# A change to a kernel

A Trainium2 kernel in raw Bass. Each change is traced through the code before it is run; then its result is given, and at the end why.

## The inputs

The reference program's inputs, by name, type and shape:

~~~text
x: float32 [1250, 512]
src: int32 [40000]
dst: int32 [40000]
L0_gnn_Wk: float32 [512, 256]
L0_gnn_bk: float32 [256]
L0_gnn_Wq: float32 [512, 256]
L0_gnn_bq: float32 [256]
L0_gnn_Wv: float32 [512, 256]
L0_gnn_bv: float32 [256]
L0_gnn_Wa: float32 [256, 512]
L0_gnn_ba: float32 [512]
L0_gnn_Wf: float32 [512, 512]
L0_gnn_bf: float32 [512]
L0_mix_Wq: float32 [512, 512]
L0_mix_bq: float32 [512]
L0_mix_Wk: float32 [512, 512]
L0_mix_bk: float32 [512]
L0_mix_Wv: float32 [512, 512]
L0_mix_bv: float32 [512]
L0_mix_Wo: float32 [512, 512]
L0_mix_bo: float32 [512]
L0_ffn_ln1_g: float32 [512]
L0_ffn_ln1_b: float32 [512]
L0_ffn_Wr: float32 [512, 64]
L0_ffn_codebook: float32 [64, 64]
L0_ffn_W1: float32 [64, 512, 256]
L0_ffn_b1: float32 [64, 256]
L0_ffn_W2: float32 [64, 256, 512]
L0_ffn_b2: float32 [64, 512]
L0_ffn_Ws1: float32 [512, 1024]
L0_ffn_bs1: float32 [1024]
L0_ffn_Ws2: float32 [1024, 512]
L0_ffn_bs2: float32 [512]
L0_ffn_ffln_g: float32 [512]
L0_ffn_ffln_b: float32 [512]
L0_ffn_Wf1: float32 [512, 256]
L0_ffn_bf1: float32 [256]
L0_ffn_Wf2: float32 [256, 512]
L0_ffn_bf2: float32 [512]
~~~

## The kernel

This version passes the check below. Parts that the changes do not touch are left out, as marked.

~~~python
from contextlib import ExitStack
import numpy as np
import concourse.bass as bass
from concourse import mybir
F32 = mybir.dt.float32
F32R = mybir.dt.float32r
BF16 = mybir.dt.bfloat16
F16 = mybir.dt.float16
I32 = mybir.dt.int32
U32 = mybir.dt.uint32
ALU = mybir.AluOpType
ACT = mybir.ActivationFunctionType
AX = mybir.AxisListType
N, D, P = 1250, 512, 125
T = N // P
KD = D // 128
# ... lines 17 to 20 left out
E, TOPK, DFF, DSH = 64, 2, 256, 1024
B = 128
RANKS = -(-N // B) * B
U = 4
# ... lines 25 to 27 left out
CHUNKS = [(0, 500), (500, 500), (1000, 250)]
# ... lines 29 to 32 left out
COLS = {}
for _name, _n in (("mbq", 4), ("gbq", 2), ("gbk", 2), ("ba", 4), ("bs1", 8), ("bf1", 2), ("g1", 4),
                  ("b1ln", 4), ("gf", 4), ("bfln", 4), ("eb1", 2 * E)):
    COLS[_name] = (sum(n for _, n in COLS.values()), _n)
NCOLS = sum(n for _, n in COLS.values())
ROWS = {"mbk": 0, "mbv": 1, "mbo": 2, "gbf": 3, "bs2": 4, "bf2": 5, "gbv": 6}
class Turns:
# ... lines 40 to 45 left out
    def bank(self, name, i):
        return self.place[name][i] % RING
    def filled(self, name, i):
        return self.place[name][i] + 1
    def read(self, g):
        return self.who[g], self.who[:g + 1].count(self.who[g])
    def group_read(self, name, i):
        return self.read(self.place[name][i])
TURNS = Turns([
# ... lines 55 to 57 left out
    ("mix_o", ["dve"] * 20),
    ("moT", ["act"] * 10),
    ("mix_wo", ["dve"] * 10),
    ("gnn_qk", ["act"] * 12),
# ... lines 62 to 76 stand in the diff
        eng.wait_ge(sem, value)
def block_kernel(nc, A, out):
    ctx = ExitStack()
    with ctx:
# ... lines 81 to 84 left out
        def sem(name):
            return ctx.enter_context(nc.semaphore(name))
# ... lines 87 to 92 left out
        ident = keep("ident", [128, 128], F32)
        cols = keep("cols", [128, NCOLS], F32)
        rows = keep("rows", [128, len(ROWS), D], F32)
        XR = keep("XR", [P, T, D], F32)
        st = keep("st", [P, T, 6], F32)
        mv = keep("mv", [P, T, 2], F32)
        mv2 = keep("mv2", [P, T, 2], F32)
        rs = keep("rs", [P, T], F32)
        eps = keep("eps", [P, 1], F32)
        Wr_s = keep("Wr_s", [128, KD, E], F32)
        cbT_s = keep("cbT_s", [E, E], F32)
        b2_s = keep("b2_s", [E, D], F32)
# ... lines 105 to 107 left out
        wtop = keep("wtop", [P, T, TOPK], F32)
# ... lines 109 to 164 left out
        tf = ph("tf", [P, 2, D], F32, 30)
        yz = ph("yz", [P, T, D], F32, 102)
        HM = ph("HM", [P, T, D], F32, 20)
        hT = ph("hT", [128, KD, N], F32, 60)
        Ws1_s = ph("Ws1_s", [128, KD, DSH], F32, 80)
        Ws2_s = ph("Ws2_s", [128, DSH // 128, D], F32, 0)
        hsT = ph("hsT", [128, 2, DSH // 128, 250], F32, 96)
        Wf1_s = ph("Wf1_s", [128, KD, DFF], F32, 16)
        Wf2_s = ph("Wf2_s", [128, 2, D], F32, 112)
# ... lines 174 to 180 left out
        combT = ph("combT", [E, N], F32, 54)
# ... lines 182 to 196 left out
        Yt = ph("Yt", [P, 2, TOPK, D], F32, 80)
        fz = ph("fz", [P, 2, D], F32, 88)
        fT = ph("fT", [128, KD, N], F32, 60)
        f1T = ph("f1T", [128, 2, N], F32, 96)
        outS = ph("outS", [P, 2, D], F32, 92)
        ps = ctx.enter_context(nc.psum_tensor("ps", [128, 8 * 512], F32))
        def bank(b, n, p=128, off=0):
            return ps[0:p, b * 512 + off:b * 512 + off + n]
# ... lines 205 to 217 left out
        ws1_in, ws2_in, wf1_in, wf2_in = sem("ws1_in"), sem("ws2_in"), sem("wf1_in"), sem("wf2_in")
        st_in = [sem(f"st_in{i}") for i in range(4)]
        w_in = [sem(f"w_in{u}") for u in range(U)]
        consts = sem("consts")
# ... lines 222 to 227 stand in the diff
        tk_made, ek_made, kf_made = sem("tk_made"), sem("ek_made"), sem("kf_made")
        kv_summed, kvb_made = sem("kv_summed"), sem("kvb_made")
        kv_used = sem("kv_used")
        split_made = sem("split_made")
# ... lines 232 to 244 left out
        y_made, z_made, z_out = sem("y_made"), sem("z_made"), sem("z_out")
# ... lines 246 to 253 left out
        yt_in = [sem(f"yt_in{i}") for i in range(2)]
        yt_used, fz_made = sem("yt_used"), sem("fz_made")
# ... lines 256 to 258 left out
        def col(name, i, n=1, p=128):
            o = COLS[name][0] + i
            return cols[0:p, o:o + n]
        def row(name, n=D):
            return rows[0:P, ROWS[name], 0:n]
        def in_range(group):
            return nc.s_assert_within(group, 0, EC // EG - 1, skip_runtime_bounds_check_because=
                                      "first group + count is at most the number of groups, as made on VectorE")
        @blk.sync
        def _(sp):
# ... lines 269 to 272 left out
            for j, w in enumerate(("mWqT", "mWkT", "mWvT")):
# ... lines 274 to 277 left out
            for j, w in enumerate(("gWq", "gWk", "gWv")):
# ... lines 279 to 281 left out
            sp.dma_start(b2_s[:, :], A["b2"]).then_inc(small_in, 16)
# ... lines 283 to 288 left out
            sp.wait_ge(filled, TURNS.filled("mix_o", 19))
            for j, w in enumerate(("src", "dst")):
# ... lines 291 to 303 left out
            sp.wait_ge(filled, TURNS.filled("gnn_f", 9))
            sp.dma_start(Ws2_s[:, :, :], A["Ws2"].rearrange("(k p) n -> p k n", p=128)).then_inc(ws2_in, 16)
            sp.dma_start(Wf1_s[:, :, :], A["Wf1"].rearrange("(p k) n -> p k n", k=KD)).then_inc(wf1_in, 16)
            sp.dma_start(Ws1_s[:, :, :], A["Ws1"].rearrange("(p k) n -> p k n", k=KD)).then_inc(ws1_in, 16)
# ... lines 308 to 319 left out
            sp.dma_start(Wf2_s[:, :, :], A["Wf2"].rearrange("(p k) n -> p k n", k=2)).then_inc(wf2_in, 16)
# ... lines 321 to 323 left out
            for t in range(T):
                if t >= 2:
                    sp.wait_ge(yt_used, t - 1)
                sp.dma_start(Yt[:, t % 2], y_v[t]).then_inc(yt_in[t % 2], 16)
# ... lines 328 to 334 left out
        def _(gp):
            nc.gpsimd.memset(ident[:, :], 0.0)
            nc.gpsimd.memset(eps[:, :], 1e-5)
# ... lines 338 to 340 left out
            nc.gpsimd.affine_select(out=ident[:, :], in_=ident[:, :], compare_op=ALU.not_equal, fill=1.0,
# ... lines 342 to 344 left out
            for t in range(T):
                gp.wait_ge(xn_made, t + 1)
                nc.gpsimd.tensor_tensor(XR[:, t, :], xs[:, t, :], xn[:, t, :], ALU.add)
            gp.drain()
            for t in range(T):
                nc.gpsimd.tensor_tensor(XR[:, t, :], XR[:, t, :], row("mbo"), ALU.add)
            gp.drain().then_inc(xr_made, 1)
            gp.wait_ge(act_read, TURNS.group_read("xnT", 8)[1])
            gp.wait_ge(dve_read, TURNS.group_read("xnT", 9)[1])
            nc.gpsimd.memset(vt[:, :, :, 128:129], 1.0)
            gp.drain().then_inc(consts, 1)
            gp.wait_ge(filled, TURNS.filled("mix_o", 19))
# ... lines 357 to 379 left out
            for b, (lo_b, n_b) in enumerate(at_range):
# ... lines 381 to 386 left out
            for i in range(4):
                gp.wait_ge(qk_out[i], 32)
            nc.gpsimd.memset(C[:, :, N:NQ], 0.0)
# ... lines 390 to 406 stand in the diff
            nc.gpsimd.memset(ones[:, :], 1.0)
            gp.drain()
            nc.gpsimd.tensor_copy(iotaE[:, :], iotaE_i[:, :])
            nc.gpsimd.affine_select(out=ltri[:, :], in_=ones[:, :], compare_op=ALU.is_gt, fill=0.0,
# ... lines 411 to 416 stand in the diff
                for t in range(T):
                    gp.indirect_dma_start(
                        out=list_d, out_offset=bass.IndirectOffsetOnAxis(ap=posi[:, k, t:t + 1], axis=0),
                        in_=toki[:, k, t:t + 1], in_offset=None).then_inc(list_made, 16)
            gp.wait_ge(list_made, 16 * TOPK * T)
            gp.wait_ge(dve_read, TURNS.group_read("rank", 2)[1])
# ... lines 423 to 426 left out
            def wait_alone(s, value, j=0):
                gp.wait_ge(s, value)
                nc.gpsimd.tensor_tensor(carry[:, j, :], eps[0:1, :], eps[0:1, :], ALU.add)
# ... lines 430 to 485 left out
        def _(v):
            V_ = nc.vector
            def reads(name, i):
                v.wait_ge(filled, TURNS.filled(name, i))
            def stats(src, mvt, tiles):
                for t in tiles:
                    V_.bn_stats(st[:, t, :], src[:, t, :])
                v.drain()
                for t in tiles:
                    V_.bn_aggr(mvt[:, t, :], st[:, t, :])
                v.drain().then_inc(ln_var, 1)
            def inverse_std(count):
                v.wait_ge(ln_std, count)
                V_.reciprocal(rs[:, :], rs[:, :])
                v.drain()
            def normalise(dst, src, mvt, t):
                return V_.tensor_scalar(dst, src, mvt[:, t, 0:1], rs[:, t:t + 1], ALU.subtract, ALU.mult)
# ... lines 503 to 507 left out
            for t in range(T):
                normalise(xn[:, t, :], xs[:, t, :], mv, t).then_inc(xn_made, 1)
            for t in range(1, T, 2):
                reads("xnT", t)
                V_.tensor_copy(xnT[:, :, t * P:t * P + P],
                               bank(TURNS.bank("xnT", t), 4 * P).rearrange("p (k n) -> p k n", k=4)).then_inc(dve_read, 1)
            for m in range(KD):
                for c, (o, n) in enumerate(CHUNKS):
                    i = 3 * m + c
                    v.wait_ge(feat_q, i + 1)
                    V_.scalar_tensor_tensor(qT[:, m, o:o + n], eq[:, i % 2, 0:n], 1.0, rq[:, i % 2, 0:n],
                                            ALU.min, ALU.add).then_inc(qT_made, 1)
# ... lines 520 to 522 left out
            for t in range(T):
                reads("mix_kv", 2 * t)
                V_.tensor_tensor(tk[:, t % 2, :], bank(TURNS.bank("mix_kv", 2 * t), D, P), row("mbk"), ALU.add).then_inc(dve_read, 1)
# ... lines 526 to 530 left out
                V_.tensor_tensor(vt[:, t % 2, :, 0:128], bank(TURNS.bank("mix_kv", 2 * t + 1), D, P).rearrange("p (k n) -> p k n", k=KD),
                                 row("mbv").rearrange("p (k n) -> p k n", k=KD), ALU.add).then_inc(dve_read, 1)
# ... lines 533 to 539 left out
            for p in range(KD):
                src = ps[:, (6 + p // 2) * 512 + (p % 2) * 129:(6 + p // 2) * 512 + (p % 2) * 129 + 129]
# ... lines 542 to 546 left out
            v.wait_ge(xr_made, 1)
            for t in range(T):
# ... lines 549 to 557 left out
                for i in range(2):
                    V_.tensor_tensor(mo[:, t, 256 * i:256 * i + 256].rearrange("p (k h d) -> p k h d", k=2, h=2),
                                     pairs[i][:, :, 0:128].rearrange("p k (h d) -> p k h d", h=2),
                                     zt[:, t % 2, 4 * i:4 * i + 4].rearrange("p (k h) -> p k h", k=2).unsqueeze(3).to_broadcast([P, 2, 2, 64]),
                                     ALU.mult).then_inc(dve_read, 1)
            for t in range(T):
                reads("mix_wo", t)
                V_.tensor_tensor(XR[:, t, :], bank(TURNS.bank("mix_wo", t), D, P), XR[:, t, :], ALU.add).then_inc(dve_read, 1)
# ... lines 566 to 570 left out
            for i in range(4):
                v.wait_ge(act_read, TURNS.group_read("gnn_qk", 3 * i + 2)[1])
# ... lines 573 to 579 left out
            for t in range(T):
                reads("gnn_v", t)
                V_.tensor_tensor(V[:, t, :, 0:3:2, :], bank(TURNS.bank("gnn_v", t), HEADS * DK, P).rearrange("p (h j d) -> p h j d", j=2, d=DK),
                                 row("gbv", HEADS * DK).rearrange("p (h j d) -> p h j d", j=2, d=DK), ALU.add).then_inc(dve_read, 1)
# ... lines 584 to 589 left out
            V_.tensor_tensor(ov[:, 2, :], ov[:, 0, :], ov[:, 1, :], ALU.mult)
            v.drain()
            V_.tensor_tensor(ov[:, 0, :], ov[:, 2, :], gi[:, 0, :], ALU.mult)
            V_.tensor_tensor(ov[:, 1, :], ov[:, 2, :], gi[:, 1, :], ALU.mult)
# ... lines 594 to 598 left out
            V_.tensor_scalar(lo, lo, -1.0, float(EC // EG), ALU.mult, ALU.add)
            v.drain()
            V_.tensor_scalar(lim[:, 4:5], hi, -1.0, None, ALU.add)
# ... lines 602 to 610 left out
            for b, (lo_b, n_b) in enumerate(at_range):
# ... lines 612 to 619 left out
            def keep_heads(i, step):
                if step == 0:
                    v.wait_ge(den_kept, i + 1)
                if step < 4:
                    a, o = step // 2, (step % 2) * (PIECE // 2)
                    V_.reciprocal(rden[:, a, o:o + PIECE // 2], rden[:, a, o:o + PIECE // 2])
# ... lines 626 to 631 left out
                V_.scalar_tensor_tensor(aggT[32 * (h % 4):32 * (h % 4) + 32, h // 4, o:o + HALF].rearrange("p (a n) -> p a n", a=2),
                                        sums_of(i, 96 * j, 32), 0.0, rden[32 * j + 32:32 * j + 64, :, :], ALU.max, ALU.mult)
                if step == 5:
                    v.drain().then_inc(head_kept, 1)
            for n in range(HEADS * 2 * T):
# ... lines 637 to 639 left out
                    v.wait_ge(att_used, n // 2 - 1)
                o = (i % 2) * HALF
                V_.tensor_tensor(att[:, n % 4, :, :], scores_of(n), C[:, s, o:o + HALF].rearrange("p (a n) -> p a n", a=2), ALU.mult).then_inc(att_made, 1)
                if n % 2 and i >= 1 and 1 <= s <= 6:
# ... lines 644 to 665 stand in the diff
                V_.tensor_scalar(prob[:, 5 * i:5 * i + 5, :], bank(TURNS.bank("logit", i), 5 * E, P).rearrange("p (t e) -> p t e", t=5),
                                 1 / 0.7, None, ALU.mult).then_inc(dve_read, 1)
            v.drain()
            V_.tensor_reduce(sm[:, 0, :], prob[:, :, :], axis=AX.X, op=ALU.max)
            v.drain()
            V_.tensor_scalar(sm[:, 0, :], sm[:, 0, :], -1.0, None, ALU.mult)
            v.drain().then_inc(lmax_made, 1)
            v.wait_ge(prob_exp, T)
            V_.reciprocal(sm[:, 1, :], sm[:, 1, :])
            v.drain()
            V_.tensor_tensor(prob[:, :, :], prob[:, :, :], sm[:, 1, :].unsqueeze(2).to_broadcast([P, T, E]), ALU.mult)
# ... lines 677 to 682 left out
            V_.tensor_tensor(sm[:, 2, :].unsqueeze(2), top8[:, :, 0:1], top8[:, :, 1:2], ALU.add)
            v.drain()
            V_.reciprocal(sm[:, 2, :], sm[:, 2, :])
# ... lines 686 to 688 left out
            V_.tensor_tensor(wtop[:, :, :], top8[:, :, 0:TOPK], sm[:, 2, :].unsqueeze(2).to_broadcast([P, T, TOPK]), ALU.mult)
# ... lines 690 to 693 left out
            V_.tensor_tensor(Mb[:, :, :], M1[:, :, :], M2[:, :, :], ALU.add)
            v.drain().then_inc(m_made, 1)
            V_.tensor_tensor(prob[:, :, :], M1[:, :, :], wtop[:, :, 0:1].to_broadcast([P, T, E]), ALU.mult)
            V_.tensor_tensor(tmpr[:, :, :], M2[:, :, :], wtop[:, :, 1:2].to_broadcast([P, T, E]), ALU.mult)
            v.drain()
            V_.tensor_tensor(prob[:, :, :], prob[:, :, :], tmpr[:, :, :], ALU.add)
            v.drain()
            V_.tensor_scalar(prob[:, :, :], prob[:, :, :], 4.0, None, ALU.mult)
            v.drain().then_inc(comb_made, 1)
            for i in range(2):
                reads("rank", i)
                V_.tensor_copy(rankS[:, 5 * i:5 * i + 5, :], bank(TURNS.bank("rank", i), 5 * E, P).rearrange("p (t e) -> p t e", t=5)).then_inc(dve_read, 1)
            reads("rank", 2)
            V_.tensor_reduce(sm[0:1, 5, 0:1], bank(TURNS.bank("rank", 2), E, 1), axis=AX.X, op=ALU.max).then_inc(dve_read, 1)
            v.drain()
            for k, M in ((0, M1), (1, M2)):
                V_.tensor_tensor(tmpr[:, :, :], M[:, :, :], rankS[:, :, :], ALU.mult)
                v.drain()
                V_.tensor_reduce(sm[:, 6 + k, :], tmpr[:, :, :], axis=AX.X, op=ALU.add)
                v.drain()
                V_.scalar_tensor_tensor(posf[:, k, :], sm[:, 6 + k, :], float(E), sm[:, 3 + k, :], ALU.mult, ALU.add)
# ... lines 715 to 717 left out
            V_.tensor_scalar(sm[0:1, 5, 1:2], sm[0:1, 5, 0:1], float(B - 1), None, ALU.add)
            v.drain()
            V_.tensor_copy(rounds[:, :], sm[0:1, 5, 1:2])
            v.drain()
            V_.tensor_single_scalar(rounds[:, :], rounds[:, :], B.bit_length() - 1, ALU.logical_shift_right)
            v.drain().then_inc(round_made, 1)
# ... lines 724 to 732 stand in the diff
                if not isinstance(r, int):
                    v.wait_ge(zg_in[U - 1], 16 * (GROUPS + 1) * r)
                V_.tensor_single_scalar(gat[:, :], lst[:, :], 1, ALU.logical_shift_right)
                v.drain().then_inc(gat_made, 1)
                def group(g, first):
                    for u in range(U):
# ... lines 739 to 741 left out
                        for k in range(KD):
                            i = V_.tensor_scalar(hgT[:, u % 2, k, :], bank(u % 2, B, 128, k * B), col("g1", k), col("b1ln", k), ALU.mult, ALU.add)
                        i.then_inc(tr_read, 1)
                group(0, True)
                with v.Fori(1, GROUPS) as g:
                    group(g, False)
            v.wait_ge(cols_in, 16)
            one_round(0)
# ... lines 750 to 777 stand in the diff
            def reads(name, i):
                a.wait_ge(filled, TURNS.filled(name, i))
            def std(mvt, count):
                a.wait_ge(ln_var, count)
                S_.activation(rs[:, :].unsqueeze(2), mvt[:, :, 1:2], ACT.Sqrt, bias=eps[:, :]).then_inc(ln_std, 1)
            std(mv, 1)
            for t in range(0, T, 2):
                reads("xnT", t)
                S_.copy(xnT[:, :, t * P:t * P + P], bank(TURNS.bank("xnT", t), 4 * P).rearrange("p (k n) -> p k n", k=4)).then_inc(act_read, 1)
            a.wait_ge(cols_in, 16)
            for m in range(KD):
                for c, (o, n) in enumerate(CHUNKS):
                    i = 3 * m + c
                    reads("mix_q", i)
# ... lines 792 to 794 left out
                    S_.activation(eq[:, i % 2, 0:n], b, ACT.Exp, bias=col("mbq", m))
                    S_.activation(rq[:, i % 2, 0:n], b, ACT.Relu, bias=col("mbq", m)).then_inc(act_read, 1)
                    a.drain().then_inc(feat_q, 1)
            a.wait_ge(qT_made, 12)
            for t in range(T):
# ... lines 800 to 802 left out
                S_.activation(ek[:, t % 2, :], tk[:, t % 2, :], ACT.Exp).then_inc(ek_made, 1)
            for t in range(T):
                reads("moT", t)
                S_.copy(moT[:, :, t * P:t * P + P], bank(TURNS.bank("moT", t), 4 * P).rearrange("p (k n) -> p k n", k=4)).then_inc(act_read, 1)
            for i in range(4):
                for c, (o, n) in enumerate(CHUNKS):
                    reads("gnn_qk", 3 * i + c)
                    if i >= 2 and c == 0:
                        a.wait_ge(split_made, i - 1)
                    S_.activation(fqk[:, i % 2, o:o + n], bank(TURNS.bank("gnn_qk", 3 * i + c), n), ACT.Identity,
                                  bias=col("gbq" if i < 2 else "gbk", i % 2)).then_inc(act_read, 1)
            a.wait_ge(filled, TURNS.filled("gnn_v", 9))
            a.wait_ge(range_made, 1)
            at_range = [a.value_load(ranges[b:b + 1, 1:2], min_val=1, max_val=EC // EG) for b in range(T)]
            def keep_counts(b):
                a.wait_ge(c_sum, b + 1)
                S_.copy(C[:, b, 0:N], ps[0:P, (b % 2) * 1536:(b % 2) * 1536 + N]).then_inc(c_kept, 1)
            for b, n_b in enumerate(at_range):
                if b == 0:
                    a.drain().then_inc(dA_used[0], 1)
                with a.Fori(0, n_b) as g:
                    a.drain()
                    a.wait_ge(dA_made[b], g + 1)
                    S_.activation(sqA[:, :, :], dA[:, :, :], ACT.Square).then_inc(dA_used[b], 1)
                    a.drain()
                    for j in range(EG):
                        a.wait_ge(oh_used[b], g * EG + j + 1)
                        S_.activation(ohA[:, j, :], sqA[:, j, :], ACT.Relu, bias=1.0, scale=-1.0).then_inc(ohA_made[b], 1)
# ... lines 831 to 835 left out
            def keep_den(i):
# ... lines 837 to 839 left out
                S_.activation(rden[:, :, :], sums_of(i, 0, 128), ACT.Identity, bias=tiny[:, :]).then_inc(den_kept, 1)
            for n in range(HEADS * 2 * T):
# ... lines 842 to 844 left out
                S_.activation(b, b, ACT.Exp, scale=float(DK) ** -0.5).then_inc(s_exp, 1)
                if s == 1 and n % 2 == 0 and i >= 1:
                    keep_den(i - 1)
            keep_den(HEADS - 1)
            for m in range(KD):
                for c, (o, n) in enumerate(CHUNKS):
# ... lines 851 to 859 stand in the diff
                                      bias=col("b1ln", k), scale=col("g1", k))
                i.then_inc(act_read, 1)
            for c, (o, n) in enumerate(CHUNKS):
                reads("rT", c)
                S_.copy(rTs[:, o:o + n], bank(TURNS.bank("rT", c), n, E)).then_inc(act_read, 1)
# ... lines 865 to 882 stand in the diff
                n = E * r + U * g + u
                a.wait_ge(h_done, n + 1)
                at_least(a, e_done, n - 1)
                for m in range(2):
                    i = S_.activation(ehT[:, u % 2, m, :], bank(2 + u % 2, B, 128, m * B), ACT.Silu,
                                      bias=cols[:, bass.ds(COLS["eb1"][0] + m + 2 * (U * g + u), 1)])
                i.then_inc(h_read, 1)
            def result(r, g, u):
# ... lines 891 to 893 left out
                S_.copy(eo[:, u, :], bank(4 + u % 2, D)).then_inc(e_read, 1)
            def one_round(r):
                def group(g, first):
                    for u in range(U):
                        hidden(r, g, u)
# ... lines 899 to 905 left out
                    group(g, False)
                result(r, GROUPS - 1, U - 1)
            one_round(0)
# ... lines 909 to 926 stand in the diff
            def turn(name, i):
                g = TURNS.place[name][i]
                if g >= RING:
                    who, count = TURNS.read(g - RING)
                    pe.wait_ge(act_read if who == "act" else dve_read, count)
                return TURNS.bank(name, i)
            def read_by_now(name, i):
                who, count = TURNS.group_read(name, i)
                pe.wait_ge(act_read if who == "act" else dve_read, count)
            pe.wait_ge(consts, 1)
            for t in range(T):
                pe.wait_ge(xn_made, t + 1)
                b = turn("xnT", t)
                for k in range(KD):
                    i = nc.tensor.transpose(bank(b, P, 128, k * P), xn[:, t, k:D:KD], ident[0:P, 0:P])
                i.then_inc(filled, 1)
            read_by_now("xnT", 8)
            read_by_now("xnT", 9)
            pe.wait_ge(mw_in, 48)
            for m in range(KD):
                for c, (o, n) in enumerate(CHUNKS):
                    b = turn("mix_q", 3 * m + c)
                    for k in range(KD):
                        i = MM(bank(b, n), mW[:, 0, k, m * 128:m * 128 + 128], xnT[:, k, o:o + n], start=k == 0, stop=k == KD - 1)
                    i.then_inc(filled, 1)
            def sum_kv(t):
                pe.wait_ge(kf_made, t + 1)
                read_by_now("mix_kv", 2 * t + 1)
                for p in range(KD):
                    i = MM(bank(6 + p // 2, 129, 128, (p % 2) * 129), kf[:, t % 2, p * 128:p * 128 + 128], vt[:, t % 2, p, :],
                           start=t == 0 and p % 2 == 0, stop=t == T - 1 and p % 2 == 1, skip_group_check=True)
                i.then_inc(kv_used, 1)
            for t in range(T):
                for w in range(2):
                    b = turn("mix_kv", 2 * t + w)
                    for k in range(KD):
                        i = MM(bank(b, D, P), xnT[:, k, t * P:t * P + P], mW[:, 1 + w, k, :], start=k == 0, stop=k == KD - 1)
                    i.then_inc(filled, 1)
# ... lines 965 to 970 left out
            for t in range(T):
                for i in range(2):
                    b = turn("mix_o", 2 * t + i)
                    for j in range(2):
                        k = MM(bank(b, 130, P, 130 * j), qT[:, 2 * i + j, t * P:t * P + P], kvb[:, 2 * i + j, :], start=True, stop=True)
                    k.then_inc(filled, 1)
            for t in range(T):
                read_by_now("mix_o", 2 * t + 1)
                b = turn("moT", t)
                for k in range(KD):
                    i = nc.tensor.transpose(bank(b, P, 128, k * P), mo[:, t, k * 128:k * 128 + 128], ident[0:P, 0:P])
                i.then_inc(filled, 1)
            pe.wait_ge(mwo_in, 16)
            for t in range(T):
                read_by_now("moT", t)
                b = turn("mix_wo", t)
                for k in range(KD):
                    i = MM(bank(b, D, P), moT[:, k, t * P:t * P + P], mWo[:, k, :], start=k == 0, stop=k == KD - 1)
                i.then_inc(filled, 1)
            pe.wait_ge(gw_in, 48)
            for i in range(4):
                for c, (o, n) in enumerate(CHUNKS):
                    b = turn("gnn_qk", 3 * i + c)
                    for k in range(KD):
                        j = MM(bank(b, n), gW[:, i // 2, k, (i % 2) * 128:(i % 2) * 128 + 128], xnT[:, k, o:o + n], start=k == 0, stop=k == KD - 1)
                    j.then_inc(filled, 1)
            for t in range(T):
                b = turn("gnn_v", t)
                for k in range(KD):
                    i = MM(bank(b, HEADS * DK, P), xnT[:, k, t * P:t * P + P], gW[:, 2, k, :], start=k == 0, stop=k == KD - 1)
                i.then_inc(filled, 1)
            for i in range(RING):
                read_by_now("gnn_v", 9 - i)
            pe.wait_ge(range_made, 1)
            at_range = [pe.value_load(ranges[b:b + 1, 1:2], min_val=1, max_val=EC // EG) for b in range(T)]
            for b, n_b in enumerate(at_range):
                if b >= 2:
                    pe.wait_ge(c_kept, b - 1)
                for o, n in BANKED:
                    i = MM(ps[0:P, (b % 2) * 1536 + o:(b % 2) * 1536 + o + n], zeros[0:1, 0:P], zeros[0:1, 0:n],
                           start=True, stop=False, skip_group_check=True)
                i.then_inc(oh_used[b], EG)
                with pe.Fori(0, n_b) as g:
                    for j in range(EG):
                        pe.wait_ge(oh_made[b], g * EG + j + 1)
                        pe.wait_ge(ohA_made[b], g * EG + j + 1)
                        for o, n in BANKED:
                            i = MM(ps[0:P, (b % 2) * 1536 + o:(b % 2) * 1536 + o + n], ohA[:, j, :], ohB[:, j, o:o + n],
# ... lines 1019 to 1021 left out
            def scores(n):
# ... lines 1023 to 1028 left out
                for a in range(2):
                    o = (i % 2) * HALF + a * PIECE
                    j = MM(scores_of(n)[:, a, :], Kst[:, h % 4, s * P:s * P + P], Qst[:, h % 4, o:o + PIECE], start=True, stop=True)
# ... lines 1032 to 1034 left out
            def sums(m):
# ... lines 1036 to 1039 left out
                for a in range(2):
                    for j in range(2):
                        h = 2 * (i // 2) + j
                        k = MM(sums_of(i, 64 * j, 64)[:, a, :], V[:, s, h // 2, j:j + 2, :], att[:, (2 * m + j) % 4, a, :],
# ... lines 1044 to 1058 left out
            for m in range(KD):
                for c, (o, n) in enumerate(CHUNKS):
                    b = turn("gnn_a", 3 * m + c)
                    for k in range(2):
                        i = MM(bank(b, n), Wa_s[:, k, m:D:KD], aggT[:, k, o:o + n], start=k == 0, stop=k == 1)
                    i.then_inc(filled, 1)
            read_by_now("gnn_a", 11)
            for t in range(T):
                b = turn("gnn_f", t)
                for k in range(KD):
                    i = MM(bank(b, D, P), h1T[:, k, t * P:t * P + P], Wf_s[:, k, :], start=k == 0, stop=k == KD - 1)
                i.then_inc(filled, 1)
            for t in range(T):
                pe.wait_ge(z_made, t + 1)
                b = turn("hT", t)
# ... lines 1074 to 1079 stand in the diff
                b = turn("rT", c)
                for k in range(KD):
                    i = MM(bank(b, n, E), Wr_s[:, k, :], hT[:, k, o:o + n], start=k == 0, stop=k == KD - 1)
                i.then_inc(filled, 1)
            read_by_now("rT", 2)
            for c in range(2):
                b = turn("logit", c)
# ... lines 1087 to 1092 stand in the diff
                for t in (range(5 * c, 5 * c + 5) if c < 2 else (T,)):
                    o = (t - 5 * c) * E
                    for q in range(min(t + 1, T)):
                        i = MM(bank(b, E, P, o), (ltri if q == t else ones)[:, :], Mb[:, q, :], start=q == 0, stop=q == min(t, T - 1))
                i.then_inc(filled, 1)
            pe.wait_ge(comb_made, 1)
            for c, (t0, n) in enumerate(((0, 4), (4, 4), (8, 2))):
                b = turn("combT", c)
# ... lines 1101 to 1129 stand in the diff
            R = pe.value_load(rounds[0:1, 0:1], min_val=1, max_val=RANKS // B)
            def transposes(r, g, u):
                n = E * r + U * g + u
                pe.wait_ge(zg_in[u], 16 * ((GROUPS + 1) * r + g + 1))
                at_least(pe, tr_read, n - 1)
                for k in range(KD):
                    i = nc.tensor.transpose(bank(u % 2, B, 128, k * B), Zg[:, u, k:D:KD], ident[:, :])
                i.then_inc(tr_done, 1)
            def hidden(r, g, u):
# ... lines 1139 to 1142 left out
                for m in range(2):
                    for k in range(KD):
                        i = MM(bank(2 + u % 2, B, 128, m * B), W1[u][:, k, m:DFF:2], hgT[:, u % 2, k, :], start=k == 0, stop=k == KD - 1)
                i.then_inc(h_done, 1)
            def result(r, g, u):
# ... lines 1148 to 1150 left out
                for m in range(2):
                    i = MM(bank(4 + u % 2, D), ehT[:, u % 2, m, :], W2[u][:, m, :], start=m == 0, stop=m == 1)
                i.then_inc(e_done, 1)
            def one_round(r):
                def group(g, first):
                    for u in range(U):
                        transposes(r, g, u)
                        if u:
                            hidden(r, g, u - 1)
# ... lines 1160 to 1163 left out
                        elif not first:
                            hidden(r, g - 1, U - 1)
# ... lines 1166 to 1169 left out
                hidden(r, GROUPS - 1, U - 1)
                result(r, GROUPS - 1, U - 2)
                result(r, GROUPS - 1, U - 1)
            one_round(0)
            with pe.If(R > 1):
                with pe.Fori(1, R) as r:
                    one_round(r)
# ... lines 1177 to 1207 stand in the diff
    g = {k: np.asarray(a) for k, a in inputs.items()}
    def pk(a, k):
        return a.reshape(128, k)
    def kp(a):
# ... lines 1212 to 1219 left out
    arrays = {
        "x": g["x"], "cols": cols, "rows": rows,
        "src": g["src"].reshape(EC, P).T, "dst": g["dst"].reshape(EC, P).T,
# ... lines 1223 to 1234 left out
~~~

## The check

Each version is built for the chip and then run in the instruction-level simulator with its race detector on. The run must end, and the outputs must be finite and agree with the reference within bounds. A version can fail by a data race, a semaphore race, a deadlock, NaN or inf, wrong values, a read of memory that it has not written, or a refusal by the build. The simulator fills memory that was never written with NaN and refuses most reads of bytes that still belong to an earlier tile.

## Change 1, to the kernel above

~~~diff
--- before.py
+++ after.py
@@ -62,15 +62,20 @@
     ("gnn_v", ["dve"] * 10),
     ("gnn_a", ["act"] * 12),
     ("gnn_f", ["dve"] * 10),
-    ("hT", ["act"] * 10),
+    ("hT", ["act", "dve"] * 5),
     ("rT", ["act"] * 3),
     ("logit", ["dve"] * 2),
+    ("hidden", ["act"] * 8),
     ("rank", ["dve"] * 3),
     ("combT", ["act"] * 3),
-    ("shared", (["act"] * 4) + (["act"] * 4 + ["dve"] * 2) * 4 + ["dve"] * 2),
-    ("fT", ["act"] * 10),
-    ("f1", ["act"] * 6),
-    ("f2", ["dve"] * 10),
+    ("shared", ["dve"] * 2), ("hidden", ["act"] * 4),
+    ("shared", ["dve"] * 2), ("hidden", ["act"] * 4),
+    ("shared", ["dve"] * 2), ("hidden", ["act"] * 4),
+    ("shared", ["dve"] * 4),
+    ("fT", ["act", "dve"] * 2), ("f1", ["act"] * 2),
+    ("fT", ["act", "dve"] * 2), ("f2", ["dve"] * 4), ("f1", ["act"] * 2),
+    ("fT", ["act", "dve"]), ("f2", ["dve"] * 4), ("f1", ["act"] * 2),
+    ("f2", ["dve"] * 2),
 ])
 def at_least(eng, sem, value):
     if not isinstance(value, int) or value > 0:
@@ -222,6 +227,9 @@
         filled = sem("filled")
         act_read, dve_read = sem("act_read"), sem("dve_read")
         ln_var, ln_std = sem("ln_var"), sem("ln_std")
+        y_var, y_std, z_var, z_std, f_var, f_std = (sem("y_var"), sem("y_std"), sem("z_var"), sem("z_std"),
+                                                    sem("f_var"), sem("f_std"))
+        xy_kept = sem("xy_kept")
         xn_made, xr_made = sem("xn_made"), sem("xr_made")
         feat_q = sem("feat_q")
         qT_made = sem("qT_made")
@@ -390,17 +398,16 @@
             nc.gpsimd.memset(Qst[:, :, N:NQ].bitcast(F32), 0.0)
             gp.drain().then_inc(pads_made, 1)
             z_v = z_d.rearrange("(t p) d -> t p d", p=P)
-            gp.wait_ge(filled, TURNS.filled("gnn_f", 9))
             for t in range(T):
                 gp.wait_ge(y_made, t + 1)
-                nc.gpsimd.tensor_tensor(XR[:, t, :], XR[:, t, :], yz[:, t, :], ALU.add)
-            gp.drain().then_inc(xr_made, 1)
+                nc.gpsimd.tensor_tensor(XR[:, t, :], XR[:, t, :], yz[:, t, :], ALU.add).then_inc(xy_kept, 1)
             for t in range(T):
                 gp.wait_ge(z_made, t + 1)
                 gp.dma_start(z_v[t], yz[:, t, :]).then_inc(z_out, 16)
             nc.gpsimd.iota(iotaE_i[:, :], pattern=[[1, E]], base=0, channel_multiplier=0)
             gp.wait_ge(z_out, 16 * T)
-            gp.wait_ge(act_read, TURNS.group_read("hT", 9)[1])
+            gp.wait_ge(act_read, TURNS.group_read("hT", 8)[1])
+            gp.wait_ge(dve_read, TURNS.group_read("hT", 9)[1])
             nc.gpsimd.iota(toki[:, :, :], pattern=[[1, TOPK], [TOPK * P, T]], base=0, channel_multiplier=TOPK)
             nc.gpsimd.memset(nobody[:, :], NOBODY)
             nc.gpsimd.memset(lst[:, :], NOBODY)
@@ -411,6 +418,9 @@
                                     base=0, pattern=[[1, P]], channel_multiplier=-1)
             gp.drain().then_inc(consts, 1)
             gp.dma_start(list_d.rearrange("(p n) o -> p (n o)", p=128), nobody[:, :]).then_inc(list_clear, 16)
+            gp.wait_ge(xy_kept, T)
+            for t in range(T):
+                nc.gpsimd.tensor_tensor(XR[:, t, :], XR[:, t, :], row("bf2"), ALU.add).then_inc(xy_kept, 1)
             gp.wait_ge(list_clear, 16)
             gp.wait_ge(pos_made, 1)
             for k in range(TOPK):
@@ -644,22 +654,37 @@
                     keep_heads(i - 1, s - 1)
             for step in range(6):
                 keep_heads(HEADS - 1, step)
-            for t in range(T):
-                reads("gnn_f", t)
-                V_.tensor_tensor(tf[:, t % 2, :], bank(TURNS.bank("gnn_f", t), D, P), row("gbf"), ALU.add).then_inc(dve_read, 1)
+            def spread(src, mvt, t, made):
+                V_.bn_stats(st[:, t, :], src)
                 v.drain()
-                V_.scalar_tensor_tensor(XR[:, t, :], tf[:, t % 2, :], 0.0, XR[:, t, :], ALU.max, ALU.add)
-            v.drain()
-            stats(XR, mv, range(T))
-            inverse_std(2)
-            for t in range(T):
-                normalise(yz[:, t, :], XR[:, t, :], mv, t).then_inc(y_made, 1)
-            v.drain()
-            stats(yz, mv2, range(T))
-            inverse_std(3)
-            v.wait_ge(xr_made, 2)
-            for t in range(T):
-                normalise(yz[:, t, :], yz[:, t, :], mv2, t).then_inc(z_made, 1)
+                V_.bn_aggr(mvt[:, t, :], st[:, t, :])
+                v.drain().then_inc(made, 1)
+            def norm_tile(dst, src, mvt, t, std):
+                v.wait_ge(std, t + 1)
+                V_.reciprocal(rs[:, t:t + 1], rs[:, t:t + 1])
+                v.drain()
+                return normalise(dst, src, mvt, t)
+            for t in range(T + 2):
+                if t < T:
+                    reads("gnn_f", t)
+                    V_.tensor_tensor(tf[:, t % 2, :], bank(TURNS.bank("gnn_f", t), D, P), row("gbf"), ALU.add).then_inc(dve_read, 1)
+                    v.drain()
+                    V_.scalar_tensor_tensor(XR[:, t, :], tf[:, t % 2, :], 0.0, XR[:, t, :], ALU.max, ALU.add)
+                    v.drain()
+                    spread(XR[:, t, :], mv, t, y_var)
+                if 1 <= t <= T:
+                    norm_tile(yz[:, t - 1, :], XR[:, t - 1, :], mv, t - 1, y_std).then_inc(y_made, 1)
+                    v.drain()
+                    spread(yz[:, t - 1, :], mv2, t - 1, z_var)
+                if t >= 2:
+                    v.wait_ge(xy_kept, t - 1)
+                    norm_tile(yz[:, t - 2, :], yz[:, t - 2, :], mv2, t - 2, z_std).then_inc(z_made, 1)
+            for t in range(1, T, 2):
+                reads("hT", t)
+                for k in range(KD):
+                    i = V_.tensor_scalar(hT[:, k, t * P:t * P + P], bank(TURNS.bank("hT", t), P, 128, k * P),
+                                         col("g1", k), col("b1ln", k), ALU.mult, ALU.add)
+                i.then_inc(dve_read, 1)
             V_.tensor_scalar(row("bs2"), row("bs2"), 0.25, None, ALU.mult)
             for i in range(2):
                 reads("logit", i)
@@ -724,9 +749,8 @@
             for c in range(5):
                 for k in range(2):
                     t = 2 * c + k
-                    g = shared_out(c, k)
-                    reads("shared", g)
-                    V_.scalar_tensor_tensor(HM[:, t, :], bank(TURNS.bank("shared", g), D, P), 0.25, row("bs2"), ALU.mult, ALU.add).then_inc(dve_read, 1)
+                    reads("shared", t)
+                    V_.scalar_tensor_tensor(HM[:, t, :], bank(TURNS.bank("shared", t), D, P), 0.25, row("bs2"), ALU.mult, ALU.add).then_inc(dve_read, 1)
             R = v.value_load(rounds[0:1, 0:1], min_val=1, max_val=RANKS // B)
             def one_round(r):
                 v.wait_ge(lst_in, 16 * (r + 1))
@@ -750,28 +774,39 @@
             with v.If(R > 1):
                 with v.Fori(1, R) as r:
                     one_round(r)
-            for t in range(T):
-                v.wait_ge(yt_in[t % 2], 16 * (t // 2 + 1))
-                V_.scalar_tensor_tensor(HM[:, t, :], Yt[:, t % 2, 0, :], wtop[:, t, 0:1], HM[:, t, :], ALU.mult, ALU.add)
-                v.drain()
-                V_.scalar_tensor_tensor(HM[:, t, :], Yt[:, t % 2, 1, :], wtop[:, t, 1:2], HM[:, t, :], ALU.mult, ALU.add)
-                v.drain().then_inc(yt_used, 1)
-            stats(HM, mv, range(T))
-            inverse_std(4)
-            for t in range(T):
-                if t >= 2:
-                    v.wait_ge(filled, TURNS.filled("fT", t - 2))
-                normalise(fz[:, t % 2, :], HM[:, t, :], mv, t).then_inc(fz_made, 1)
-                V_.tensor_tensor(XR[:, t, :], XR[:, t, :], row("bf2"), ALU.add)
-                v.drain()
-                V_.tensor_tensor(XR[:, t, :], XR[:, t, :], HM[:, t, :], ALU.add)
-            v.drain()
-            for t in range(T):
+            def f_read(t):
+                reads("fT", t)
+                for k in range(KD):
+                    i = V_.tensor_scalar(fT[:, k, t * P:t * P + P], bank(TURNS.bank("fT", t), P, 128, k * P),
+                                         col("gf", k), col("bfln", k), ALU.mult, ALU.add)
+                i.then_inc(dve_read, 1)
+            def output(t):
                 reads("f2", t)
                 if t >= 2:
                     v.wait_ge(out_sent[t % 2], 16 * (t // 2))
                 V_.tensor_tensor(outS[:, t % 2, :], bank(TURNS.bank("f2", t), D, P), XR[:, t, :], ALU.add).then_inc(dve_read, 1)
                 v.drain().then_inc(out_made, 1)
+            v.wait_ge(xy_kept, 2 * T)
+            for t in range(T + 3):
+                if t < T:
+                    v.wait_ge(yt_in[t % 2], 16 * (t // 2 + 1))
+                    V_.scalar_tensor_tensor(HM[:, t, :], Yt[:, t % 2, 0, :], wtop[:, t, 0:1], HM[:, t, :], ALU.mult, ALU.add)
+                    v.drain()
+                    V_.scalar_tensor_tensor(HM[:, t, :], Yt[:, t % 2, 1, :], wtop[:, t, 1:2], HM[:, t, :], ALU.mult, ALU.add)
+                    v.drain().then_inc(yt_used, 1)
+                    spread(HM[:, t, :], mv, t, f_var)
+                if 1 <= t <= T:
+                    if t >= 3:
+                        v.wait_ge(filled, TURNS.filled("fT", t - 3))
+                    norm_tile(fz[:, (t - 1) % 2, :], HM[:, t - 1, :], mv, t - 1, f_std).then_inc(fz_made, 1)
+                    V_.tensor_tensor(XR[:, t - 1, :], XR[:, t - 1, :], HM[:, t - 1, :], ALU.add)
+                if t >= 3 and t % 2:
+                    f_read(t - 2)
+                if t == T:
+                    for i in range(4):
+                        output(i)
+            for i in range(4, T):
+                output(i)
         @blk.scalar
         def _(a):
             S_ = nc.scalar
@@ -851,9 +886,16 @@
                     i = 3 * m + c
                     reads("gnn_a", i)
                     S_.activation(h1T[:, m, o:o + n], bank(TURNS.bank("gnn_a", i), n), ACT.Relu, bias=col("ba", m)).then_inc(act_read, 1)
-            std(mv, 2)
-            std(mv2, 3)
-            for t in range(T):
+            def std_tile(mvt, t, var, done):
+                a.wait_ge(var, t + 1)
+                S_.activation(rs[:, t:t + 1], mvt[:, t, 1:2], ACT.Sqrt, bias=eps[:, :]).then_inc(done, 1)
+            for t in range(T + 1):
+                if t < T:
+                    std_tile(mv, t, y_var, y_std)
+                if t:
+                    a.wait_ge(y_made, t)
+                    std_tile(mv2, t - 1, z_var, z_std)
+            for t in range(0, T, 2):
                 reads("hT", t)
                 for k in range(KD):
                     i = S_.activation(hT[:, k, t * P:t * P + P], bank(TURNS.bank("hT", t), P, 128, k * P), ACT.Identity,
@@ -865,18 +907,21 @@
             a.wait_ge(lmax_made, 1)
             for t in range(T):
                 S_.activation(prob[:, t, :], prob[:, t, :], ACT.Exp, bias=sm[:, 0, t:t + 1], accum_out=sm[:, 1, t:t + 1]).then_inc(prob_exp, 1)
+            def shared_hidden(c):
+                for i in range(4):
+                    reads("hidden", 4 * c + i)
+                    for k in range(2):
+                        j = S_.activation(hsT[:, c % 2, 2 * i + k, :], bank(TURNS.bank("hidden", 4 * c + i), 250, 128, 250 * k), ACT.Silu, bias=col("bs1", 2 * i + k))
+                    j.then_inc(act_read, 1)
+            a.wait_ge(z_out, 16 * T)
+            shared_hidden(0)
+            shared_hidden(1)
             for c, tiles in enumerate(((0, 4), (4, 4), (8, 2))):
                 reads("combT", c)
                 S_.copy(combT[:, tiles[0] * P:(tiles[0] + tiles[1]) * P], bank(TURNS.bank("combT", c), tiles[1] * P, E)).then_inc(act_read, 1)
-            for c in range(5):
-                if c >= 2:
-                    a.wait_ge(filled, TURNS.filled("shared", shared_out(c - 2, 1)))
-                for i in range(4):
-                    g = shared_hid(c, i)
-                    reads("shared", g)
-                    for k in range(2):
-                        j = S_.activation(hsT[:, c % 2, 2 * i + k, :], bank(TURNS.bank("shared", g), 250, 128, 250 * k), ACT.Silu, bias=col("bs1", 2 * i + k))
-                    j.then_inc(act_read, 1)
+            for c in range(2, 5):
+                a.wait_ge(filled, TURNS.filled("shared", 2 * c - 3))
+                shared_hidden(c)
             a.wait_ge(round_made, 1)
             R = a.value_load(rounds[0:1, 0:1], min_val=1, max_val=RANKS // B)
             def hidden(r, g, u):
@@ -909,18 +954,27 @@
             with a.If(R > 1):
                 with a.Fori(1, R) as r:
                     one_round(r)
-            std(mv, 4)
-            for t in range(T):
+            def f_read(t):
                 reads("fT", t)
                 for k in range(KD):
                     i = S_.activation(fT[:, k, t * P:t * P + P], bank(TURNS.bank("fT", t), P, 128, k * P), ACT.Identity,
                                       bias=col("bfln", k), scale=col("gf", k))
                 i.then_inc(act_read, 1)
-            for c, (o, n) in enumerate(CHUNKS):
+            def f1_read(c):
+                o, n = CHUNKS[c]
                 for m in range(2):
                     i = 2 * c + m
                     reads("f1", i)
                     S_.activation(f1T[:, m, o:o + n], bank(TURNS.bank("f1", i), n), ACT.Silu, bias=col("bf1", m)).then_inc(act_read, 1)
+            for t in range(T):
+                std_tile(mv, t, f_var, f_std)
+                if t >= 2 and t % 2 == 0:
+                    f_read(t - 2)
+                if t == 6:
+                    f1_read(0)
+            f_read(8)
+            f1_read(1)
+            f1_read(2)
         @blk.tensor
         def _(pe):
             MM = nc.tensor.matmul
@@ -1074,6 +1128,7 @@
                 for k in range(KD):
                     i = nc.tensor.transpose(bank(b, P, 128, k * P), yz[:, t, k:D:KD], ident[0:P, 0:P])
                 i.then_inc(filled, 1)
+            read_by_now("hT", 8)
             read_by_now("hT", 9)
             pe.wait_ge(small_in, 48)
             for c, (o, n) in enumerate(CHUNKS):
@@ -1087,6 +1142,26 @@
                 for t in range(5):
                     i = MM(bank(b, E, P, t * E), rTs[:, (5 * c + t) * P:(5 * c + t + 1) * P], cbT_s[:, :], start=True, stop=True)
                 i.then_inc(filled, 1)
+            pe.wait_ge(ws1_in, 16)
+            pe.wait_ge(ws2_in, 16)
+            def shared_hidden(c):
+                for g in range(4):
+                    b = turn("hidden", 4 * c + g)
+                    for k2 in range(2):
+                        for k in range(KD):
+                            i = MM(bank(b, 250, 128, 250 * k2), Ws1_s[:, k, (2 * g + k2) * 128:(2 * g + k2 + 1) * 128],
+                                   hT[:, k, c * 250:c * 250 + 250], start=k == 0, stop=k == KD - 1)
+                    i.then_inc(filled, 1)
+            def shared_rows(c):
+                read_by_now("hidden", 4 * c + 3)
+                for t in (2 * c, 2 * c + 1):
+                    b = turn("shared", t)
+                    MM(bank(b, D, P), combT[:, t * P:t * P + P], b2_s[:, :], start=True, stop=False)
+                    for k in range(DSH // 128):
+                        i = MM(bank(b, D, P), hsT[:, c % 2, k, (t % 2) * P:(t % 2) * P + P], Ws2_s[:, k, :], start=False, stop=k == DSH // 128 - 1)
+                    i.then_inc(filled, 1)
+            shared_hidden(0)
+            shared_hidden(1)
             pe.wait_ge(m_made, 1)
             for c in range(3):
                 b = turn("rank", c)
@@ -1101,29 +1176,11 @@
                 for t in range(n):
                     i = nc.tensor.transpose(bank(b, P, E, t * P), prob[:, t0 + t, :], ident[0:P, 0:P])
                 i.then_inc(filled, 1)
-            pe.wait_ge(ws1_in, 16)
-            pe.wait_ge(ws2_in, 16)
-            def shared_rows(c):
-                read_by_now("shared", shared_hid(c, 3))
-                if c == 0:
-                    read_by_now("combT", 2)
-                for k2 in range(2):
-                    t = 2 * c + k2
-                    b = turn("shared", shared_out(c, k2))
-                    MM(bank(b, D, P), combT[:, t * P:t * P + P], b2_s[:, :], start=True, stop=False)
-                    for k in range(DSH // 128):
-                        i = MM(bank(b, D, P), hsT[:, c % 2, k, k2 * P:k2 * P + P], Ws2_s[:, k, :], start=False, stop=k == DSH // 128 - 1)
-                    i.then_inc(filled, 1)
-            for c in range(5):
-                for g in range(4):
-                    b = turn("shared", shared_hid(c, g))
-                    for k2 in range(2):
-                        for k in range(KD):
-                            i = MM(bank(b, 250, 128, 250 * k2), Ws1_s[:, k, (2 * g + k2) * 128:(2 * g + k2 + 1) * 128],
-                                   hT[:, k, c * 250:c * 250 + 250], start=k == 0, stop=k == KD - 1)
-                    i.then_inc(filled, 1)
-                if c:
-                    shared_rows(c - 1)
+            read_by_now("combT", 2)
+            for c in range(3):
+                shared_rows(c)
+                shared_hidden(c + 2)
+            shared_rows(3)
             shared_rows(4)
             for i in range(RING):
                 read_by_now("shared", len(TURNS.place["shared"]) - 1 - i)
@@ -1177,31 +1234,41 @@
             pe.wait_ge(tr_read, R * E)
             pe.wait_ge(h_read, R * E)
             pe.wait_ge(e_read, R * E)
-            for t in range(T):
-                pe.wait_ge(fz_made, t + 1)
-                b = turn("fT", t)
-                for k in range(KD):
-                    i = nc.tensor.transpose(bank(b, P, 128, k * P), fz[:, t % 2, k:D:KD], ident[0:P, 0:P])
-                i.then_inc(filled, 1)
-            pe.wait_ge(wf1_in, 16)
-            pe.wait_ge(wf2_in, 16)
-            for c, (o, n) in enumerate(CHUNKS):
-                read_by_now("fT", min(T - 1, (o + n) // P - 1))
+            def f_transposed(tiles):
+                for t in tiles:
+                    pe.wait_ge(fz_made, t + 1)
+                    b = turn("fT", t)
+                    for k in range(KD):
+                        i = nc.tensor.transpose(bank(b, P, 128, k * P), fz[:, t % 2, k:D:KD], ident[0:P, 0:P])
+                    i.then_inc(filled, 1)
+            def f1(c):
+                o, n = CHUNKS[c]
+                last = (o + n) // P - 1
+                read_by_now("fT", last)
+                read_by_now("fT", last - 1)
                 for m in range(2):
                     b = turn("f1", 2 * c + m)
                     for k in range(KD):
                         i = MM(bank(b, n), Wf1_s[:, k, m:DFF:2], fT[:, k, o:o + n], start=k == 0, stop=k == KD - 1)
                     i.then_inc(filled, 1)
-            for t in range(T):
-                read_by_now("f1", 2 * min(2, t // 4) + 1)
-                b = turn("f2", t)
-                for k in range(2):
-                    i = MM(bank(b, D, P), f1T[:, k, t * P:t * P + P], Wf2_s[:, k, :], start=k == 0, stop=k == 1)
-                i.then_inc(filled, 1)
-def shared_hid(c, i):
-    return i if c == 0 else 4 + 6 * (c - 1) + i
-def shared_out(c, k):
-    return 4 + 6 * c + 4 + k if c < 4 else 4 + 6 * 4 + k
+            def f2(tiles):
+                for t in tiles:
+                    read_by_now("f1", 2 * min(2, t // 4) + 1)
+                    b = turn("f2", t)
+                    for k in range(2):
+                        i = MM(bank(b, D, P), f1T[:, k, t * P:t * P + P], Wf2_s[:, k, :], start=k == 0, stop=k == 1)
+                    i.then_inc(filled, 1)
+            pe.wait_ge(wf1_in, 16)
+            pe.wait_ge(wf2_in, 16)
+            f_transposed(range(0, 4))
+            f1(0)
+            f_transposed(range(4, 8))
+            f2(range(0, 4))
+            f1(1)
+            f_transposed(range(8, T))
+            f2(range(4, 8))
+            f1(2)
+            f2(range(8, T))
 def kernel(**inputs):
     import concourse.bacc as bacc
     from concourse.bass_utils import run_bass_kernel_spmd
~~~

### Trace

1. Hunks in order.
 - TURNS: hT readers alternate act/dve. Hidden activations become "hidden" turns, "shared" holds only outputs, and fT/f1/f2 are interleaved.
 - New semaphores y_var, y_std, z_var, z_std, f_var, f_std and xy_kept.
 - GpSimd: XR+yz per tile with xy_kept, the gnn_f wait and second xr_made dropped, hT waits split, bf2 added to XR here.
 - VectorE: pipelined double norm over XR, yz, mv, mv2, rs; odd hT reads; shared index t; final phase pipelined over T+3 trips with odd fT reads and output().
 - ScalarE: std_tile, even hT reads, shared_hidden before combT, final loop with f_read and f1_read.
 - TensorE: hidden 0 and 1 ahead of rank, shared_rows reordered, final phase as f_transposed/f1/f2. Helpers shared_hid and shared_out removed.

2. First norm pipeline: can it deadlock? VectorE t=0 gives y_var=1. At t=1 it gives y_var=2, takes y_std>=1, writes yz[0], and gives y_made=1, z_var=1. ScalarE t=1 does std(mv,1) on y_var>=2, then waits y_made>=1 and z_var>=1, giving z_std=1. VectorE t=2 gives y_var=3 before it needs y_std>=2 and z_std>=1. At t=10 only norm(9) and z norm 8 run, and at t=11 z norm 9 with z_std>=10, from ScalarE's trip 10. Every wait has an earlier producer.

3. Is rs[:, t] overwritten while in use? The mv2 square root writes it only after z_var>=t+1, which follows normalise and `v.drain()`. The f root follows f_var, later still. Closed. The in-place yz norm waits `xy_kept, t - 1`, so GpSimd has finished reading yz[t-2] by then.

4. yz[0] is now written while TensorE still reads h1T and Wf_s for later gnn_f turns. Their offsets are left out, so whether they meet 102..122 KiB cannot be told. This stays unresolved.

5. GpSimd bf2 add: it waits xy_kept>=10, so all first adds are complete. VectorE waits xy_kept>=20 before touching XR. row("bs2") is a different row. Closed.

6. VectorE now reads col("g1") for hT before its own `v.wait_ge(cols_in, 16)`. ScalarE waited cols_in before feat_q, and VectorE waited feat_q for every qT chunk, so the load is ordered before it. Closed.

7. Middle turn order. TensorE issues hT, rT, logit, hidden 0-7, rank, combT, shared 0-1, hidden 8-11, shared 2-3, hidden 12-15, shared 4-5, hidden 16-19, shared 6-9, which is the list. ScalarE reads even hT, rT, hidden 0-7, combT, hidden 8-19: list order. VectorE reads odd hT, logit, rank, shared: list order. hsT slot reuse at c=2 waits filled shared 1, the last reader of slot 0. hsT at 96..112 meets yz; `a.wait_ge(z_out, 16 * T)` and the hidden fills after the hT transposes cover that. The Turns constructor is left out; that it appends a repeated name cannot be confirmed from print.

8. Final turns, numbered from 0: fT0-3 = 0-3, f1_0,1 = 4,5, fT4-7 = 6-9, f2_0-3 = 10-13, f1_2,3 = 14,15, fT8,9 = 16,17, f2_4-7 = 18-21, f1_4,5 = 22,23, f2_8,9 = 24,25. TensorE issues exactly this. VectorE reads fT1, 3, 5, 7, then outputs 0-3 at t=10, fT9 at t=11, then outputs 4-9: list order too.

9. Is ScalarE in list order? `read` counts "act" entries up to the turn. Above the base, the list gives fT0=1, fT2=2, f1_0=3, f1_1=4, fT4=5, fT6=6, f1_2=7, f1_3=8, fT8=9, f1_4=10, f1_5=11. The loop runs f_read(0) at t=2, f_read(2) at t=4, f_read(4) then f1_read(0) at t=6, f_read(6) at t=8, then f_read(8), f1_read(1), f1_read(2). Actual increments are fT0=1, fT2=2, fT4=3, f1_0=4, f1_1=5, fT6=6, fT8=7, f1_2=8, f1_3=9, f1_4=10, f1_5=11. The two orders differ.

10. Effect on f2_0: `read_by_now("f1", 1)` waits for base+4, reached by f1_0 alone, while f1T[:,1,0:500] comes from f1_1. Does anything else order it? TensorE passed fz_made>=8 for fT7 before f2_0. fz 7 needs f_std>=8, from std_tile(7), issued on ScalarE after f1_read(0). The Trainium skill gives ScalarE as strict FIFO. So f1_1 is finished, by that indirect chain. This place closes.

11. Effect on f2_4: `read_by_now("f1", 3)` waits base+8. Actual +8 is f1_2, and f1_3 gives +9. The second matmul (k=1) reads f1T[:,1,500:625], which f1_3 writes over 500:1000. Other orderings before f2_4: fT8 and fT9 need fz_made 9 and 10, hence f_std 10 from std_tile(9), which ScalarE issues before f_read(8) and f1_read(1). They therefore say nothing about f1_3. The turn wait for g18 goes back RING places. Banks 6 and 7 serve the kv sums, so RING looks like 6, giving g12, f2_2 on dve_read; even the immediately preceding act turns would ask no more than base+9 only if fT8 itself were the target, which needs RING=2. No chain from f1_3 reaches f2_4: a TensorE read and a ScalarE write of the same SBUF bytes are unordered.

12. PSUM as well: f2_7 (g21) with RING 6 waits for g15, f1_3, by count 8, again met by f1_2. TensorE may write the bank that ScalarE is still reading for f1_3. The skill's PSUM page counts such access as a collision.

13. Do the shifted counts also deadlock? f1(1) needs fT6 at +6, actual +6. f1(2) needs fT8 at +9, actual f1_3 at +9, and fT8 is earlier. f2_8 needs +11, which is all. The fT8 and fT9 turns wait f2_0 and f2_1 outputs, made at VectorE t=10 before f_read(9) at t=11, and filled by TensorE beforehand. ScalarE's f1_read(0) at t=6 needs f1(0), issued ahead of fT4, which needs odd fT3 read at VectorE t=5. No cycle.

14. Weighing: f2_4 against f1_3 on f1T is unordered on every schedule, since the awaited count is one short; the bank reuse at f2_7 is second. The unseen constructor and the unseen h1T placement are lesser risks, the latter also a race if it exists. The forecast is a data race in the final phase.

Verdict before the run: it fails with a data race (chance of passing: 7 in 100).

### Result

The version failed with a data race.

~~~text
RaceCondition: Single-core race (core 0)
READ(f1T_158) without proper synchronization with prior op WRITE(f1T_158) which is Activation instruction #1019, but this READ is only synchronized with Activation instructions through #1018.
Prior Instruction I-5683 : ACT Activation wait:S[filled]>=193 out=[dt.float32@f1T_158_set+1750:[[2500, 128], [1, 500]]] in=[dt.float32@ps_set:[[4096, 128], [1, 500]], dt.float32@cols_50_set+21:[[166, 128], [1, 1]], 1, 0] func=ActivationFunctionType.Silu  update:S[act_read]++1
Current Instruction I-8823 :  PE Matmult out=[dt.float32@ps_set+1536:[[4096, 125], [1, 512]]] in=[dt.float32@Wf2_s_131_set+512:[[1024, 128], [1, 512]], dt.float32@f1T_158_set+1750:[[2500, 128], [1, 125]]] start_tensor_calc=False stop_tensor_calc=True tile_size=(128, 128) tile_position=(0, 0)  update:S[filled]++1
~~~

## Trying a fix

Step 11 found this fault: f1T_158 at offset +1750 is f1T[:,1,500:], written by I-5683 and read by Matmult I-8823, covered only through #1018. ScalarE's calls must follow TURNS. Moving `f1_read(0)` before `f_read(4)` and `f1_read(1)` before `f_read(8)` mends both misplacements.

~~~diff
--- before.py
+++ after.py
@@ -969,10 +969,10 @@
             for t in range(T):
                 std_tile(mv, t, f_var, f_std)
+                if t == 6:
+                    f1_read(0)
                 if t >= 2 and t % 2 == 0:
                     f_read(t - 2)
-                if t == 6:
-                    f1_read(0)
+            f1_read(1)
             f_read(8)
-            f1_read(1)
             f1_read(2)
         @blk.tensor
~~~

ScalarE then counts fT0, fT2, f1_0, f1_1, fT4, fT6, f1_2, f1_3, fT8, f1_4, f1_5, as TURNS does, so +4 and +8 cover both halves of each chunk and the bank reuse at f2_7. The new waits should not deadlock: f1(0) needs fT3, read by VectorE at t=5, and f1(1) needs fT7, read at t=9; neither needs the delayed read. A fault hidden behind the first, in left-out placements, is the remaining risk. Chance of passing: 88 in 100.

The patched version passed the check.

The run confirms, in simulation and not on a chip, that list order cures the fault and keeps the pipelining. The patch gives up only ScalarE's earlier reads of fT4 and fT8. No run tested either move alone. By the counts of step 9, the second move alone already makes f1_3 count 8. The first puts f1_1 at count 4, and step 10's chain already protected f1_1's data. The forecast's "+4 and +8 cover both halves of each chunk" is false for chunk 2, which needs +11. The printed final phase shows no other place to mend.

## Why change 1 failed

`read` turns a turn into the count of the same reader's turns in the `TURNS` list up to and including that turn. That rule comes from the code. A wait for that count covers the turn only if the turn's increment is among the reader's first ones up to that count, which list order guarantees. A turn read earlier than its place, as fT4 and fT8 were, is still covered; one read later, as f1_1 and f1_3 were, is not covered by the count and needs another chain. Before the change the list had every fT turn ahead of every f1 turn, and ScalarE read them in that order.

A chip is exposed too (not run): the skill's overview says engines synchronize only through semaphores.

The trace in hindsight. The forecast was right. Step 11 decided it, on the orders of step 9. Step 10 holds as well. Step 11's "RING looks like 6" was a guess that the message agrees with: f1_3 waits filled >= 193, so 177 turns precede the phase, f2_4 is turn 195, and 195 mod 6 = 3 is the printed bank (1536 / 512). The patched version keeps step 4's early yz writes and step 7's repeated names and passes, which settles both for the check. Step 12's second fault, f2_7 waiting for f1_3's bank by count 8, was not reported. It is gone from the patched version, where count 8 is f1_3.

To carry over. When a wait target is computed from a list of turns shared by several readers, write each reader's increments in its real program order beside the list after any reordering or software pipelining. An equal total does not show that count n belongs to turn n. Where a turn comes later than its count, look for another chain that orders it, as step 10 did, before calling it a race.
